# A change to a kernel

A Trainium2 kernel in raw Bass. Each change is traced through the code before it is run; then its result is given, and at the end why.

## The inputs

The reference program's inputs, by name, type and shape:

~~~text
x: float32 [32, 32, 128]
itok_B_0_8: int32 [32]
itok_B_0_2: int32 [32]
condB_tauraws: float32 [32]
cond_256: float32 [32, 32]
condB_bn2: float32 [32]
cond_1024: float32 [32, 128]
itok_B_0_7: int32 [32]
L0_cond_W1: float32 [10, 128, 32]
L0_cond_b1: float32 [10, 32]
L0_cond_W2: float32 [10, 32, 128]
L0_cond_b2: float32 [10, 128]
L0_cond_gamma: float32 [10, 128]
L0_cond_beta: float32 [10, 128]
L0_ffn_w_router: float32 [128, 16]
L0_ffn_w_fc: float32 [16, 128, 64]
L0_ffn_w_gate: float32 [16, 128, 64]
L0_ffn_w_proj: float32 [16, 64, 128]
L1_cond_W1: float32 [128, 32]
L1_cond_b1: float32 [32]
L1_cond_v: float32 [32]
L1_ffn_Wg: float32 [128, 8]
L1_ffn_W1: float32 [8, 128, 512]
L1_ffn_b1: float32 [8, 512]
L1_ffn_W2: float32 [8, 512, 128]
L1_ffn_b2: float32 [8, 128]
L2_cond_tau_ctx: float32 []
L2_cond_Wg: float32 [128, 256]
L2_cond_bg: float32 [128]
L2_cond_Wn1: float32 [32, 128]
L2_cond_bn1: float32 [32]
L2_cond_Wsoma: float32 [128, 128]
L2_cond_bsoma: float32 [128]
L2_cond_Wtemp: float32 [128, 128]
L2_cond_btemp: float32 [128]
L2_cond_Wout: float32 [128, 128]
L2_cond_gamma: float32 [128]
L2_cond_beta: float32 [128]
L2_ffn_U1: float32 [128, 32]
L2_ffn_V1: float32 [32, 512]
L2_ffn_b1: float32 [512]
L2_ffn_U2: float32 [512, 32]
L2_ffn_V2: float32 [32, 128]
L2_ffn_b2: float32 [128]
L3_cond_weight: float32 [8, 128, 128]
L3_cond_bias: float32 [8, 128]
L3_ffn_router_w: float32 [8, 128]
L3_ffn_gate_w: float32 [8, 128, 256]
L3_ffn_gate_b: float32 [8, 256]
L3_ffn_up_w: float32 [8, 128, 256]
L3_ffn_up_b: float32 [8, 256]
L3_ffn_down_w: float32 [8, 256, 128]
L3_ffn_down_b: float32 [8, 128]
~~~

## The kernel

This version passes the check below. Parts that the changes do not touch are left out, as marked.

~~~python
from contextlib import ExitStack
import concourse.bass as bass
from concourse import mybir
F32 = mybir.dt.float32
F32R = mybir.dt.float32r
BF16 = mybir.dt.bfloat16
I32 = mybir.dt.int32
U32 = mybir.dt.uint32
ALU = mybir.AluOpType
ACT = mybir.ActivationFunctionType
X_AXIS = mybir.AxisListType.X
P = 128
B, S, C = 32, 32, 128
N = B * S
TILES = N // P
BPT = P // S
HALF = 512
HALVES = N // HALF
LANGS, ADIM = 10, 32
# ... lines 20 to 22 left out
E1, FF1 = 8, 512
FCH1 = FF1 // P
TOP1 = N * 2 // E1
RANK_PARTS = P // E1
DENSE1 = 2
SLOT_TILES = TOP1 // P
SPARSE1 = E1 - DENSE1
ROW1 = C + E1
BOUND = 128.0
ROUNDS = 8
# ... lines 33 to 61 left out
PACKS = {
    "early": [("pidx", 1), ("eps", 1)],
    "l0_w1": [("w1", LANGS * ADIM), ("b1", 3)],
    "consts": [("ident", P), ("eye32", 32), ("tri_batch", P), ("ones_batch", P), ("tri_all", P),
               ("same_expert", P), ("mask_pre", 32), ("mask_post", 32),
               ("mask_cloze", 32), ("counts", 3), ("iota16", E0), ("iota8", E3),
               ("steps", ROUNDS), ("eye8", 8), ("batch_in_tile", BPT), ("parity", 2), ("lo_w", 1), ("lo_x", 1),
               ("slot_row", 2)],
# ... lines 70 to 76 stand in the diff
    "l2_all": [("wg_x", C), ("wg_ctx", C), ("bg", 1), ("wn1", HN2), ("bn1", 1), ("wn2", P), ("bn2", 1),
               ("wtemp", C), ("btemp", 1), ("wsoma", C),
               ("bsoma", 1), ("wout", C), ("gamma", 1), ("beta", 1), ("u1", P), ("v1", FF2),
               ("b1", FCH2), ("u2", FCH2 * RK2), ("v2", C), ("b2", 1)],
    "l3_small": [("cbias", C), ("router", E3), ("gate_b", E3 * FCH3), ("up_b", E3 * FCH3), ("down_b", C)],
# ... lines 82 to 85 left out
WIDTH = {pack: sum(w for _, w in fields) for pack, fields in PACKS.items()}
# ... lines 87 to 90 left out
def program(nc, dram, out):
    ctx = ExitStack()
    with ctx:
        def sb(name, shape, dt=F32):
            return ctx.enter_context(nc.sbuf_tensor(name, shape, dt))
        def sem(name):
            return ctx.enter_context(nc.semaphore(name))
        psum = ctx.enter_context(nc.psum_tensor("psum", [P, 8, HALF], F32))
# ... lines 99 to 103 left out
        def field(pack, name):
            at = 0
            for f, w in PACKS[pack]:
                if f == name:
                    return packs[pack][:, at:at + w]
                at += w
            raise KeyError(name)
        ident, eye32, pidx = field("consts", "ident"), field("consts", "eye32"), field("early", "pidx")
        x_tok = sb("x_tok", [P, TILES, C])
# ... lines 113 to 116 left out
        loaded = {name: sem("loaded_" + name) for name in list(WIDTH) + ["ids", "types", "x_ch", "x_ch2", "x_tok"]}
# ... lines 118 to 123 left out
        same_expert_h = sb("same_expert_h", [P, P], BF16)
        ones_h = sb("ones_h", [P, P], BF16)
        ones_f = sb("ones_f", [P, P])
# ... lines 127 to 132 stand in the diff
        mask_add = sb("mask_add", [P, TILES, S])
        mask_tmp = sb("mask_tmp", [P, TILES, S])
# ... lines 135 to 140 left out
        with nc.sbuf_tensor("big", [P, 8 * N], F32) as big:
            pass
        with nc.sbuf_tensor("put_0", [P, SLOT_TILES, N], F32R) as put_0, \
                nc.sbuf_tensor("put_1", [P, SLOT_TILES, N], F32R) as put_1, \
                nc.sbuf_tensor("hid_s", [P, FCH1, TOP1], F32) as hid_s, \
                nc.sbuf_tensor("x_s", [P, 2, 2, TOP1], F32R) as x_s, \
                nc.sbuf_tensor("y_s", [P, 2, 2, SLOT_TILES, C], F32R) as y_s:
            pass
        put1 = (put_0, put_1)
        TURN_BANKS = (2, 5)
# ... lines 151 to 158 left out
        with nc.sbuf_tensor("three", [P, 3 * N], F32) as three:
# ... lines 160 to 162 left out
        x_lo = sb("x_lo", [P, N], F32R)
        ad_hid = three[:, :].rearrange("p (k n) -> p k n", k=3)
        with nc.sbuf_tensor("res0", [P, TILES, C], F32) as res0:
            pass
        x_hi = sb("x_hi", [P, N], F32R)
# ... lines 168 to 171 left out
        with nc.sbuf_tensor("c0", [P, TILES, C], F32) as c0, \
                nc.sbuf_tensor("c0_ch", [P, N], F32) as c0_ch, \
                nc.sbuf_tensor("lg", [P, TILES, E0], F32) as lg:
            pass
        rows_out = sb("rows_out", [P, TILES, ROW1])
        pos_rows_b = sb("pos_rows_b", [P, 2, N], BF16)
# ... lines 178 to 193 left out
        with nc.sbuf_tensor("comb", [P, TILES, 2, E0, CAP], F32) as comb, \
                nc.sbuf_tensor("comb_t", [P, TILES, P], F32) as comb_t:
            pass
        x_rows = sb("x_rows", [P, SPARSE1 * SLOT_TILES, ROW1])
        under_comb = sb("under_comb", [P, 2 * N - SPARSE1 * SLOT_TILES * ROW1])
        slot_in = quarter[0].rearrange("p (e t i c) -> p e t i c", e=E0, t=TILES, i=BPT)
        silu0 = quarter[1][0:H0, :]
        hid0 = quarter[2][0:H0, :]
        disp = quarter[2][:, 0:TILES * SLOTS].rearrange("p (t e c) -> p t e c", t=TILES, e=E0)
# ... lines 203 to 210 stand in the diff
        half_row = WIDTH["l0_small"] // 2
        lang_all = big[:, 0:TILES * half_row].rearrange("p (t c) -> p t c", t=TILES)
# ... lines 213 to 228 left out
        choice_ready = sem("choice_ready")
        rank_ready = sem("rank_ready")
# ... lines 231 to 249 left out
        with nc.sbuf_tensor("soft_e", [P, TILES, S], F32) as soft_e:
# ... lines 251 to 253 left out
        gate1 = sb("gate1", [P, TILES, E1])
        chosen = sb("chosen", [P, TILES, E1])
        pos = sb("pos", [P, TILES, E1])
        rmax = sb("rmax", [P, TILES])
        rden = sb("rden", [P, TILES])
        pool_ch = sb("pool_ch", [P, N])
        xtok_pre = sem("xtok_pre")
        xtok_ready = sem("xtok_ready")
        attn_ready = sem("attn_ready")
        attn_done = sem("attn_done")
        spread_ready = sem("spread_ready")
        softt_ready = sem("softt_ready")
# ... lines 266 to 273 stand in the diff
        hits = sb("hits", [P, 1])
        enough_h = sb("enough_h", [P, 1], BF16)
        thr_d = sb("thr_d", [E1, 2, E1])
        ltok = sb("ltok", [P, TILES, E1])
# ... lines 278 to 283 left out
        gate1_t = sb("gate1_t", [E1, N])
        hid = big[:, :].rearrange("p (a k n) -> p a k n", a=2, k=FCH1)
        lrow_done = sem("lrow_done")
        ltok_ready = sem("ltok_ready")
        enough_ready = sem("enough_ready")
        count_ready = sem("count_ready")
        sig1_ready = sem("sig1_ready")
        gate1_ready = sem("gate1_ready")
        ptokt_ready = sem("ptokt_ready")
        ptok_ready = sem("ptok_ready")
        rows_stored = sem("rows_stored")
        pos_stored = sem("pos_stored")
        posrow_loaded = [sem("posrow_loaded_%d" % n) for n in range(3)]
        index_ready = sem("index_ready")
        xrows_loaded = [sem("xrows_loaded_%d" % n) for n in range(3)]
        xst_ready = sem("xst_ready")
        xshi_ready = sem("xshi_ready")
        xslo_ready = sem("xslo_ready")
        pos_ready = sem("pos_ready")
        experts_t = sem("experts_t")
        experts_done = sem("experts_done")
# ... lines 305 to 315 left out
        hid1_ready = sem("hid1_ready")
        y1_ready = sem("y1_ready")
        y1_used = sem("y1_used")
# ... lines 319 to 345 left out
        traces = pool_ch
        temporal = traces
        def batch_half(ap, h):
# ... lines 349 to 354 stand in the diff
        low_hi = x_hi
        low_w = x_lo
# ... lines 357 to 414 left out
        def _(sp):
            sp.dma_start(ids_i[:, :], dram["ids"]).then_inc(loaded["ids"], 16)
            sp.dma_start(x_ch[:, 0:HALF], dram["x_ch"][:, 0:HALF]).then_inc(loaded["x_ch"], 16)
            for name in ("l0_w1", "early"):
                sp.dma_start(packs[name][:, :], dram[name]).then_inc(loaded[name], 16)
            sp.dma_start(x_ch[:, HALF:N], dram["x_ch"][:, HALF:N]).then_inc(loaded["x_ch2"], 16)
            for name in ("l0_small", "l2_decay"):
                sp.dma_start(packs[name][:, :], dram[name]).then_inc(loaded[name], 16)
            sp.dma_start(x_tok[:, :, :], dram["x"].rearrange("(t p) c -> p t c", p=P)).then_inc(loaded["x_tok"], 16)
            sp.dma_start(packs["consts"][:, :], dram["consts"]).then_inc(loaded["consts"], 16)
            sp.dma_start(types_i[:, :], dram["types"]).then_inc(loaded["types"], 16)
            for h in range(HALVES):
                sp.wait_ge(rows_loaded[h], 64)
            for name in ("l0_gatefc", "l0_proj", "l1_small"):
                sp.dma_start(packs[name][:, :], dram[name]).then_inc(loaded[name], 16)
            for name in ("l1_w1", "l1_w2", "l2_all", "l3_small", "l3_down"):
                sp.dma_start(packs[name][:, :], dram[name]).then_inc(loaded[name], 16)
# ... lines 432 to 446 stand in the diff
                subject = sp.value_load(ids_i[0:1, 2 * B + b:2 * B + b + 1], min_val=0, max_val=SUBJ - 1)
                sp.dma_start(subj_w[:, b, :], dram["subj_w"][bass.ds(subject, 1), :, :].rearrange("a h o -> (a h) o")
                             ).then_inc(subj_loaded, 16)
            out_v = out.rearrange("b s c -> (b s) c").rearrange("(t p) c -> p t c", p=P)
            for h in range(HALVES):
                sp.wait_ge(y3_used, 2 * E3 + h + 1)
                sp.dma_start(out_v[:, 4 * h:4 * h + 4, :], x_tok[:, 4 * h:4 * h + 4, :]).then_inc(stored, 16)
            sp.wait_ge(stored, 32)
        @block.gpsimd
        def _(pool):
            steps = [0]
            def chain(ins):
                steps[0] += 1
                ins.then_inc(pool_step, 1)
                pool.wait_ge(pool_step, steps[0])
# ... lines 462 to 469 left out
            for h in range(HALVES):
                tiles = slice(4 * h, 4 * h + 4)
# ... lines 472 to 477 left out
                nc.gpsimd.tensor_copy(dst[:, :], field("consts", name))
# ... lines 479 to 484 left out
            def split1(e):
                if e == 0:
                    pool.wait_ge(loaded["l1_w1"], 16)
                    pool.wait_ge(adapt_ready, 2)
                if 2 <= e < 2 + DENSE1:
                    pool.wait_ge(up1_ready, (e - 1) * FCH1 * HALVES)
                elif e >= 2:
                    pool.wait_ge(ups_ready, 2 * (e - 1 - DENSE1))
                split(e % 2, 0, field("l1_w1", "w1")[:, e * FF1:(e + 1) * FF1]).then_inc(w_split, 1)
# ... lines 494 to 506 left out
                                              bc(field("consts", "batch_in_tile"), 1, LAG_GROUP * C // 4), ALU.mult))
# ... lines 508 to 517 left out
            for k, name in enumerate(("mask_pre", "mask_post", "mask_cloze")):
# ... lines 519 to 525 left out
                nc.gpsimd.tensor_tensor(mask_tmp[:, :, :], mask, sel, ALU.mult)
# ... lines 527 to 532 stand in the diff
            chain(nc.gpsimd.memset(decay[:, :], 1.0))
# ... lines 534 to 538 left out
            for g in range(1, STEPS2 // LAG_GROUP):
# ... lines 540 to 559 stand in the diff
            pool.wait_ge(mod_ready, 2)
            nc.gpsimd.tensor_tensor(mod_fade.rearrange("p j (b s) -> p j b s", s=STEPS2),
                                    mod[0:D2, 0:HALF].rearrange("p (j b s) -> p j b s", b=8, s=STEPS2),
                                    bc(bc(fade[0:D2, :], 1, 8), 1, 4), ALU.mult).then_inc(faded_ready, 1)
            for turn, i in enumerate(POOL_STEPS):
# ... lines 565 to 583 left out
        def _(pe):
# ... lines 585 to 721 left out
            for h in range(HALVES):
                pe.wait_ge((poolch_act, poolch_dve)[h], 1)
                mm(psum[:, 4 + h, :], field("l1_small", "router"), pool_ch[:, h * HALF:(h + 1) * HALF],
                   start=True, stop=True).then_inc(attn_ready, 1)
            units = [(e, k, h) for e in range(DENSE1) for k in range(FCH1) for h in range(HALVES)]
            UNITS = FCH1 * HALVES
            def up1(u):
                e, k, h = units[u]
                if u >= 3:
                    pe.wait_ge(hid1_ready, u - 2)
# ... lines 732 to 760 stand in the diff
                elif r == 4:
# ... lines 762 to 779 stand in the diff
                    last = mm(psum[:, bank, (t + 1) * E1:TILES * E1].rearrange("p (a e) -> p a e", e=E1),
                              ones_h[:, :], bc(flags_h[:, t * E1:(t + 1) * E1], 1, TILES - 1 - t), start=False,
# ... lines 782 to 813 stand in the diff
                    last = tr(psum[:, TURN_BANKS[n % 2], s * P:(s + 1) * P], x_rows[:, n * SLOT_TILES + s, 0:C], ident)
                last.then_inc(xst_ready, 1)
            def ups1(n):
                e = DENSE1 + n
                pe.wait_ge(w_split, e + 1)
                pe.wait_ge(xshi_ready, n + 1)
                if n == 0:
                    pe.wait_ge(y1_used, 2)
                for k in range(FCH1):
                    if k % 2 == 0 and n >= 1:
                        pe.wait_ge(hids_ready, FCH1 * (n - 1) + k + 2)
                    dst = psum[:, 3 + k // 2, (k % 2) * TOP1:(k % 2 + 1) * TOP1]
                    w = slice(k * P, (k + 1) * P)
                    mm(dst, w_lo[:, e % 2, w], x_s[:, n % 2, 0, :], start=True, stop=False)
                    mm(dst, w_hi[:, e % 2, w], x_s[:, n % 2, 0, :], start=False, stop=False)
                    if k == 0:
                        pe.wait_ge(xslo_ready, n + 1)
                    last = mm(dst, w_hi[:, e % 2, w], x_s[:, n % 2, 1, :], start=False, stop=True)
                    if k % 2 == 1:
                        last.then_inc(ups_ready, 1)
            def downs1(n):
                e = DENSE1 + n
                if n >= 2:
                    pe.wait_ge(ysplit_ready, n - 1)
                pe.wait_ge(hids_ready, FCH1 * (n + 1))
                for s in range(SLOT_TILES):
                    for k in range(FCH1):
                        at = (e * FCH1 + k) * C
                        last = mm(psum[:, OUT_BANKS[n % 2], s * C:(s + 1) * C], hid_s[:, k, s * P:(s + 1) * P],
                                  field("l1_w2", "w2")[:, at:at + C], start=(k == 0), stop=(k == FCH1 - 1))
                last.then_inc(ys_ready, 1)
            def scatter1(n):
                pe.wait_ge(ysplit_ready, n + 1)
                pe.wait_ge(put_ready, n + 1)
                for h in range(HALVES):
                    for s in range(SLOT_TILES):
                        at = max(s * P, h * HALF)
                        end = min(s * P + N - P, (h + 1) * HALF)
                        for part in range(2):
                            last = mm(psum[:, h, at - h * HALF:end - h * HALF], y_s[:, n % 2, part, s, :],
                                      put1[n % 2][:, s, at:end], start=False,
                                      stop=(n == SPARSE1 - 1 and s == SLOT_TILES - 1 and part == 1))
                    if n == SPARSE1 - 1:
                        last.then_inc(x2t_ready, 1)
                    elif h == 1:
                        last.then_inc(put_used, 1)
            pe.wait_ge(loaded["l2_all"], 16)
            def others1(h):
                if h == 0:
                    pe.wait_ge(experts_done, 4)
                    pe.wait_ge(y1_used, 4)
                mm(psum[:, h, :], field("l1_small", "b2")[0:E1, :], gate1_t[:, h * HALF:(h + 1) * HALF],
# ... lines 866 to 881 stand in the diff
            halves = [slice(h * HALF, (h + 1) * HALF) for h in range(HALVES)]
            for h, cols in enumerate(halves):
# ... lines 884 to 1081 left out
        def _(act):
# ... lines 1083 to 1096 left out
                nc.scalar.activation(std[:, tiles], bn_m[:, tiles, 1], ACT.Sqrt, bias=field("early", "eps")
                                     ).then_inc(std_ready, 1)
# ... lines 1099 to 1136 left out
            halves = [slice(h * HALF, (h + 1) * HALF) for h in range(HALVES)]
            for h, cols in enumerate(halves):
                act.wait_ge(attn_ready, h + 1)
                nc.scalar.activation(attn[:, cols], psum[0:ADIM, 4 + h, :], ACT.Tanh,
                                     bias=field("l1_small", "b1c")[0:ADIM, :]).then_inc(attn_done, 1)
            for h in range(HALVES):
                act.wait_ge(xtok_pre, h + 1)
                nc.scalar.activation(x_tok[:, 4 * h:4 * h + 4, :], psum[:, h, :].rearrange("p (t c) -> p t c", c=C),
                                     ACT.Copy).then_inc(xtok_ready, 1)
# ... lines 1146 to 1148 left out
            nc.scalar.activation(pool_ch[:, halves[0]].rearrange("p (t i s) -> p i t s", t=4, i=BPT),
                                 psum[:, BPT:2 * BPT, 0:P].rearrange("p i (t s) -> p i t s", s=S), ACT.Copy
                                 ).then_inc(poolch_act, 1)
            for h, cols in enumerate(halves):
                act.wait_ge((poolch_act, poolch_dve)[h], 1)
# ... lines 1154 to 1177 stand in the diff
                    act.wait_ge(ups_ready, 2 * (n - 1))
# ... lines 1179 to 1185 stand in the diff
                    if k == 0 and n >= 1:
                        act.wait_ge(ys_ready, n)
# ... lines 1188 to 1202 stand in the diff
                nc.scalar.activation(x_ch[:, cols], psum[:, h, :], ACT.Copy).then_inc(x2ch_ready, 1)
            act.wait_ge(net_pre, 2)
            act.wait_ge(net_ready, 1)
            nc.scalar.activation(net, psum[0:2 * HN2, 4, :], ACT.Gelu, bias=net_b).then_inc(net_ready, 1)
# ... lines 1207 to 1211 left out
            for h, cols in enumerate(halves):
                act.wait_ge(wg_pre, h + 1)
                nc.scalar.activation(gated[:, cols], psum[:, h, :], ACT.Sigmoid, bias=l2("bg")).then_inc(wg_ready, 1)
# ... lines 1215 to 1238 left out
                nc.scalar.activation(std[:, tiles], bn_m[:, tiles, 1], ACT.Sqrt, bias=field("early", "eps")
                                     ).then_inc(std_ready, 1)
# ... lines 1241 to 1285 left out
        def _(dve):
# ... lines 1287 to 1289 left out
            def chain(ins):
                steps[0] += 1
                ins.then_inc(dve_step, 1)
                dve.wait_ge(dve_step, steps[0])
# ... lines 1294 to 1417 left out
            tt(soft[:, :, :], soft[:, :, :], bc(rmax[:, :], 2, S), ALU.subtract).then_inc(rest_ready, 1)
# ... lines 1419 to 1424 left out
                                soft_e[:, :, :].rearrange("p t s -> p (t s)")).then_inc(softt_ready, 1)
# ... lines 1426 to 1450 stand in the diff
            ts(thr_d[:, 1, :], eye8, best_end[0:E1, :], None, ALU.mult).then_inc(enough_ready, 1)
            dve.wait_ge(count_ready, 9)
            low_end = bc(psum[:, 6, 0:E1], 1, TILES)
            tt(sure[:, :, :], ltok[:, :, :], bc(psum[:, 6, E1:2 * E1], 1, TILES), ALU.is_ge)
# ... lines 1455 to 1459 left out
            nc.vector.tensor_copy(tied_h[:, :], tied[:, :, :].rearrange(flat)).then_inc(choice_ready, 1)
            dve.wait_ge(rank_ready, 2)
# ... lines 1462 to 1466 left out
            nc.vector.tensor_copy(chosen_h[:, :], chosen[:, :, :].rearrange(flat)).then_inc(choice_ready, 1)
            dve.wait_ge(sig1_ready, 1)
            tt(gate1[:, :, :], chosen[:, :, :], sig1, ALU.mult).then_inc(gate1_ready, 1)
            dve.wait_ge(rank_ready, 3)
# ... lines 1471 to 1491 stand in the diff
                    cols = slice(s * P, s * P + N - P)
                    last = ts(put1[n % 2][:, s, cols], pos_rows[n][:, cols], field("consts", "slot_row")[:, s:s + 1],
# ... lines 1494 to 1527 stand in the diff
            nc.vector.tensor_copy(net_w[HN2:2 * HN2, :], field("l2_all", "wn2")[0:HN2, :])
# ... lines 1529 to 1697 left out
def layouts(inputs):
    import numpy as np
    f = {k: np.asarray(v) for k, v in inputs.items()}
    def rows(a, n=P):
        a = np.asarray(a)
        return np.concatenate([a, np.zeros((n - a.shape[0],) + a.shape[1:], a.dtype)]) if a.shape[0] < n else a
# ... lines 1704 to 1715 left out
    w2 = rows(f["L0_cond_W2"].reshape(lang_ff, C), 3 * P)
    fields = {
        "early": {"far": rows(np.where(own, 0.0, FAR)), "pidx": p[:, None], "eps": np.full((P, 1), EPS)},
        "l0_w1": {"w1": kmajor(f["L0_cond_W1"]), "b1": cols(rows(f["L0_cond_b1"].reshape(-1), 3 * P))},
        "consts": {
# ... lines 1721 to 1726 left out
            "iota16": np.tile(np.arange(E0) - E0, (P, 1)), "iota8": np.tile(np.arange(E3) - E3, (P, 1)),
# ... lines 1728 to 1733 left out
        "l0_small": {
            "table": rows(np.concatenate([f["L0_cond_b2"], f["L0_cond_gamma"], f["L0_cond_beta"]], 1)),
            "w2": chunked(w2), "router": f["L0_ffn_w_router"],
        },
        "l0_gatefc": {"gatefc": kmajor(np.concatenate([f["L0_ffn_w_gate"], f["L0_ffn_w_fc"]], 2))},
        "l0_proj": {"proj": rows(kmajor(f["L0_ffn_w_proj"]))},
# ... lines 1740 to 1746 stand in the diff
        "l2_decay": {
            "blend": np.tile(f["cond_1024"].T, (1, 4)), "taus": col(np.tile(f["condB_tauraws"].reshape(-1), 4)),
            "tau_ctx": np.tile(f["L2_cond_tau_ctx"].reshape(1, 1), (P, 1)),
        },
        "l2_all": {
# ... lines 1752 to 1756 left out
            "u1": np.tile(f["L2_ffn_U1"], (1, 4)), "v1": np.tile(f["L2_ffn_V1"], (4, 1)), "b1": cols(f["L2_ffn_b1"]),
# ... lines 1758 to 1767 left out
    arrays = {}
    for pack, names in PACKS.items():
# ... lines 1770 to 1781 stand in the diff
    arrays["subj_w"] = np.ascontiguousarray(f["L3_cond_weight"].transpose(0, 2, 1))
    return arrays
def kernel(**inputs):
    import concourse.bacc as bacc
    from concourse.bass_utils import run_bass_kernel_spmd
    arrays = layouts(inputs)
# ... lines 1788 to 1794 left out
~~~

## The check

Each version is built for the chip and then run in the instruction-level simulator with its race detector on. The run must end, and the outputs must be finite and agree with the reference within bounds. A version can fail by a data race, a semaphore race, a deadlock, NaN or inf, wrong values, a read of memory that it has not written, or a refusal by the build. The simulator fills memory that was never written with NaN and refuses most reads of bytes that still belong to an earlier tile.

## Change 1, to the kernel above

~~~diff
--- before.py
+++ after.py
@@ -70,7 +70,8 @@
     "l0_small": [("table", 3 * C), ("w2", 3 * C), ("router", E0)],
     "l0_gatefc": [("gatefc", E0 * 2 * H0)],
     "l0_proj": [("proj", E0 * C)],
-    "l1_small": [("w1c", ADIM), ("b1c", 1), ("v", 1), ("router", P), ("b1", E1 * FCH1), ("b2", C)],
+    "l1_small": [("w1c", ADIM), ("b1c", 1), ("v", 1), ("router", P), ("b1", E1 * FCH1), ("b2", C),
+                 ("slot_no", TOP1)],
     "l1_w1": [("w1", E1 * FF1)],
     "l1_w2": [("w2", E1 * FCH1 * C)],
     "l2_decay": [("blend", P), ("taus", 1), ("tau_ctx", 1)],
@@ -127,6 +128,8 @@
         ids_f = sb("ids_f", [P, 3 * B])
         types_f = sb("types_f", [P, TILES])
         lang_h = sb("lang_h", [LANGS, N], BF16)
+        with nc.sbuf_tensor("xt_lo", [P, TILES, C], F32R) as xt_lo:
+            pass
         low_rows = sb("low_rows", [P, N])
         subj_b = sb("subj_b", [SUBJ, B])
         type_sel = sb("type_sel", [P, 3, TILES])
@@ -203,8 +206,10 @@
         slot_ch = quarter[3].rearrange("p (t i e c) -> p t i e c", t=TILES, i=BPT, e=E0)
         with nc.sbuf_tensor("slot_out", [P, B // 2, C], F32) as slot_out:
             pass
+        with nc.sbuf_tensor("first_hot", [P, TILES, TOP1], F32R) as first_hot:
+            pass
         pos_rows_a = sb("pos_rows_a", [P, 4, N], BF16)
-        pos_rows = [pos_rows_a[:, n, :] for n in range(4)] + [pos_rows_b[:, n, :] for n in range(2)]
+        pos_rows = [pos_rows_a[:, 0, :]] + [pos_rows_b[:, n, :] for n in range(2)] + [pos_rows_a[:, n, :] for n in (1, 2, 3)]
         pos_t = lang_h[0:E1, :]
         slot_want = sb("slot_want", [P, 8], BF16)
         slot_index = sb("slot_index", [P, SPARSE1, 8], U32)
@@ -266,8 +271,12 @@
         pooled_ready = sem("pooled_ready")
         poolch_act = sem("poolch_act")
         poolch_dve = sem("poolch_dve")
-        lrow = slot_out[:, 0:TILES, :].rearrange("p q c -> p (q c)")
-        above_row = slot_out[:, TILES:2 * TILES, :].rearrange("p q c -> p (q c)")
+        lrow = slot_out[0:E1, 0:TILES, :].rearrange("p q c -> p (q c)")
+        above_row = pos_rows_b[:, 0, :].rearrange("p (a n) -> p a n", a=2)
+        slot_no_h = sb("slot_no_h", [P, TOP1], BF16)
+        xt_hi = x_hi[:, :].rearrange("p (t c) -> p t c", c=C)
+        first_sig = sb("first_sig", [P, TILES, 2], F32R)
+        first_gate = sb("first_gate", [P, SLOT_TILES])
         thr = sb("thr", [P, 1])
         best_thr = sb("best_thr", [P, 1])
         best_end = sb("best_end", [P, 1])
@@ -349,6 +358,10 @@
             return ap[:, :].rearrange("p (a n) -> p a n", a=2)[:, :, h * N // 4:(h + 1) * N // 4]
         def in_piece(ap, first, last):
             return ap.rearrange("p (q r) -> p q r", r=STEPS2)[:, :, first:last]
+        def slot_gate(n, s):
+            if n == 0:
+                return first_gate[:, s:s + 1]
+            return x_rows[:, n * SLOT_TILES + s, C + DENSE1 + n:C + DENSE1 + n + 1]
         tgate = res0[:, :, :].rearrange("p t c -> p (t c)")
         ynorm = c0
         y_ch = c0_ch
@@ -432,15 +445,17 @@
             sp.wait_ge(proj_ready, 4)
             for name in ("l3_gate", "l3_up"):
                 sp.dma_start(packs[name][:, :], dram[name]).then_inc(loaded[name], 16)
-            sp.wait_ge(ptok_ready, HALVES)
+            sp.wait_ge(ptok_ready, 2 * HALVES)
             sp.wait_ge(sig1_ready, 1)
             sp.dma_start(rows_dram.rearrange("(t p) c -> p t c", p=P), rows_out[:, :, :]).then_inc(rows_stored, 16)
             sp.wait_ge(experts_done, 2)
             sp.dma_start(pos_dram, pos_t[:, :]).then_inc(pos_stored, 16)
             sp.wait_ge(pos_stored, 16)
-            for n in range(SPARSE1):
+            for n in list(range(1, SPARSE1)) + [0]:
+                if n == 3:
+                    sp.wait_ge(rank_ready, 4)
                 sp.dma_start(pos_rows[n], pos_dram[DENSE1 + n:DENSE1 + n + 1, :].to_broadcast([P, N])
-                             ).then_inc(posrow_loaded[min(n, 2)], 16)
+                             ).then_inc(posrow_loaded[n - 1 if n in (1, 2) else 2], 16)
             sp.wait_ge(loaded["ids"], 16)
             sp.wait_ge(ups_ready, 2 * SPARSE1)
             for b in range(B):
@@ -527,6 +542,8 @@
                 chain(nc.gpsimd.tensor_scalar(seen_tmp[:, :], type_sel[:, k, :], count, None, ALU.mult))
                 nc.gpsimd.tensor_tensor(mask_add[:, :, :], mask_add[:, :, :], mask_tmp[:, :, :], ALU.add)
                 chain(nc.gpsimd.tensor_tensor(seen[:, :], seen[:, :], seen_tmp[:, :], ALU.add))
+            pool.wait_ge(loaded["l1_small"], 16)
+            nc.gpsimd.tensor_copy(slot_no_h[:, :], field("l1_small", "slot_no"))
             nc.gpsimd.memset(mask_tmp[:, :, :], 0.0).then_inc(consts_ready, 1)
             split1(0)
             split1(1)
@@ -540,20 +557,19 @@
                 lags(g)
             split1(2)
             def gather_rows(n):
-                pool.wait_ge(index_ready, n + 1)
-                if n >= 3:
+                pool.wait_ge(index_ready, n)
+                if n >= 4:
                     pool.wait_ge(xst_ready, n - 2)
                 for s in range(SLOT_TILES):
                     nc.gpsimd.indirect_dma_start(
                         x_rows[:, n * SLOT_TILES + s, :], None, rows_dram,
-                        bass.IndirectOffsetOnAxis(ap=slot_index[:, n, s:s + 1], axis=0)).then_inc(xrows_loaded[n % 3], 16)
+                        bass.IndirectOffsetOnAxis(ap=slot_index[:, n, s:s + 1], axis=0)).then_inc(xrows_loaded[(n - 1) % 3], 16)
             split1(3)
             pool.wait_ge(rows_stored, 16)
-            gather_rows(0)
-            gather_rows(1)
-            for n in range(2, SPARSE1):
+            for n in range(1, SPARSE1):
                 gather_rows(n)
-                split1(n + DENSE1)
+                if n >= 2:
+                    split1(n + DENSE1)
             pool.wait_ge(loaded["l2_all"], 16)
             pool.wait_ge(ysplit_ready, SPARSE1)
             negated_split(v1_w[:, :], field("l2_all", "v1"), field("consts", "lo_w")).then_inc(lagw_ready, 1)
@@ -732,29 +748,29 @@
                 if k == 0 and h == 0:
                     pe.wait_ge(w_split, e + 1)
                 mm_split(psum[:, u % 3, :], e % 2, k * P, slice(h * HALF, (h + 1) * HALF)).then_inc(up1_ready, 1)
-            def down1(e, h, pair):
-                bank = (3 if e == 0 else 0) + h
-                if pair == 0:
+            DOWN_BANKS = ((3, 4), (0, 1))
+            def down1(e, t):
+                h = t // 4
+                if t == 0:
                     pe.wait_ge(hid1_ready, (e + 1) * UNITS)
-                for t in range(4 * h + 2 * pair, 4 * h + 2 * pair + 2):
-                    for k in range(FCH1):
-                        at = (e * FCH1 + k) * C
-                        last = mm(psum[:, bank, (t % 4) * C:(t % 4 + 1) * C], hid[:, e, k, t * P:(t + 1) * P],
-                                  field("l1_w2", "w2")[:, at:at + C], start=(k == 0), stop=(k == FCH1 - 1))
-                if pair == 1:
+                for k in range(FCH1):
+                    at = (e * FCH1 + k) * C
+                    last = mm(psum[:, DOWN_BANKS[e][h], (t % 4) * C:(t % 4 + 1) * C], hid[:, 1 - e, k, t * P:(t + 1) * P],
+                              field("l1_w2", "w2")[:, at:at + C], start=(k == 0), stop=(k == FCH1 - 1))
+                if t % 4 == 3:
                     last.then_inc(y1_ready, 1)
             pe.wait_ge(xhi_ready, 2)
             pe.wait_ge(xlo_ready, 2)
             up1(0)
             pe.wait_ge(lrow_done, 2)
             for t in range(TILES):
-                last = tr(psum[:, 6, t * E1:(t + 1) * E1], lrow[0:E1, t * P:(t + 1) * P], ident[0:E1, 0:E1])
+                last = tr(psum[:, 7, t * E1:(t + 1) * E1], lrow[0:E1, t * P:(t + 1) * P], ident[0:E1, 0:E1])
             last.then_inc(ltok_ready, 1)
             up1(1)
-            pe.wait_ge(lrow_done, 3)
             for r in range(ROUNDS):
                 pe.wait_ge(enough_ready, r + 1)
-                mm(psum[:, 6, 0:1], same_expert_h[:, :], enough_h[:, :], start=True, stop=True).then_inc(count_ready, 1)
+                mm(psum[:, 6, 0:1], same_expert_h[:, :], enough_h[:, :], start=True, stop=True
+                   ).then_inc(count_ready, 1)
                 if r < 4:
                     for u in range(3 * r + 2, 3 * r + 5):
                         up1(u)
@@ -762,18 +778,33 @@
                     up1(14)
                     up1(15)
                     pe.wait_ge(loaded["l1_w2"], 16)
+                elif r == 5:
+                    for t in range(TILES):
+                        if t % 4 == 0:
+                            pe.wait_ge(hid1_ready, 14 + t // 4)
+                        last = tr(psum[:, 1 + t // 4, (t % 4) * P:(t % 4 + 1) * P],
+                                  pool_ch[:, t * P:(t + 1) * P], ident)
+                        if t % 4 == 3:
+                            last.then_inc(ptokt_ready, 1)
+                    down1(0, 0)
+                elif r == 6:
+                    down1(0, 1)
+                    down1(0, 2)
                 else:
-                    if r == 5:
-                        for t in range(TILES):
-                            last = tr(psum[:, (5, 7)[t // 4], (t % 4) * P:(t % 4 + 1) * P],
-                                      pool_ch[:, t * P:(t + 1) * P], ident)
-                            if t % 4 == 3:
-                                last.then_inc(ptokt_ready, 1)
-                    down1(0, (r - 5) // 2, (r - 5) % 2)
-            pe.wait_ge(enough_ready, 9)
+                    pe.wait_ge(hid1_ready, 16)
+                    for t in range(TILES):
+                        if t == 4:
+                            pe.wait_ge(lrow_done, 3)
+                            pe.wait_ge(sig1_ready, 1)
+                        last = tr(psum[:, (0, 7)[t // 4], (t % 4) * P:(t % 4 + 1) * P],
+                                  x_lo[:, t * P:(t + 1) * P].bitcast(F32), ident)
+                        if t % 4 == 3:
+                            last.then_inc(ptokt_ready, 1)
+                    down1(0, 3)
+            pe.wait_ge(enough_ready, ROUNDS + 1)
             mm(psum[:, 6, 0:2 * E1], ones_f[0:E1, :], thr_d[:, :, :].rearrange("p a e -> p (a e)"), start=True,
                stop=True).then_inc(count_ready, 1)
-            down1(0, 1, 1)
+            down1(0, 4)
             def ranks(bank, flags_h):
                 mm(psum[:, bank, 0:TILES * E1], tri_all_h[:, :], flags_h[:, :], start=True, stop=False)
                 for t in range(TILES - 1):
@@ -782,32 +813,49 @@
                               stop=(t == TILES - 2))
                 return last
             pe.wait_ge(choice_ready, 3)
-            pe.wait_ge(ptok_ready, 2)
+            pe.wait_ge(ptok_ready, 6)
             ranks(7, tied_h)
             for t in range(TILES):
                 last = mm(psum[:, 7, HALF - E1:HALF], ones_h[:, :], sure_h[:, t, :], start=(t == 0),
                           stop=(t == TILES - 1))
             last.then_inc(rank_ready, 1)
-            down1(1, 0, 0)
+            down1(0, 5)
             pe.wait_ge(choice_ready, 4)
             ranks(6, chosen_h).then_inc(rank_ready, 1)
-            down1(1, 0, 1)
+            down1(0, 6)
             pe.wait_ge(pos_ready, 1)
             for t in range(TILES):
                 last = tr(psum[0:E1, 5 + t // 4, (t % 4) * P:(t % 4 + 1) * P], pos[:, t, :], ident)
                 if t % 4 == 3:
                     last.then_inc(experts_t, 1)
-            down1(1, 1, 0)
-            down1(1, 1, 1)
-            pe.wait_ge(gate1_ready, 1)
-            for t in range(TILES):
-                if t == 4:
-                    pe.wait_ge(experts_done, 1)
-                last = tr(psum[0:E1, (7, 5)[t // 4], (t % 4) * P:(t % 4 + 1) * P], gate1[:, t, :], ident)
-                if t % 4 == 3:
-                    last.then_inc(experts_t, 1)
+            down1(0, 7)
+            def first_slots():
+                pe.wait_ge(ptok_ready, 6)
+                for part, src in enumerate((xt_hi, xt_lo)):
+                    for t in range(TILES):
+                        if part == 0:
+                            pe.wait_ge(pos_ready, t + 2)
+                        last = mm(psum[:, (TURN_BANKS[0], 1)[part], 0:TOP1], src[:, t, :], first_hot[:, t, :],
+                                  start=(t == 0), stop=(t == TILES - 1))
+                last.then_inc(xst_ready, 1)
+            def first_gates():
+                pe.wait_ge(lrow_done, 4)
+                for s in range(SLOT_TILES):
+                    for t in range(TILES):
+                        last = mm(psum[:, 7, 2 * s:2 * s + 2], first_hot[:, t, s * P:(s + 1) * P], first_sig[:, t, :],
+                                  start=(t == 0), stop=(t == TILES - 1))
+                last.then_inc(rank_ready, 1)
+            def gate_rows():
+                pe.wait_ge(gate1_ready, 1)
+                pe.wait_ge(choice_ready, 5)
+                for t in range(TILES):
+                    if t == 4:
+                        pe.wait_ge(experts_done, 1)
+                    last = tr(psum[0:E1, (7, 5)[t // 4], (t % 4) * P:(t % 4 + 1) * P], gate1[:, t, :], ident)
+                    if t % 4 == 3:
+                        last.then_inc(experts_t, 1)
             def turn_slots(n):
-                pe.wait_ge(xrows_loaded[n % 3], 16 * SLOT_TILES * (n // 3 + 1))
+                pe.wait_ge(xrows_loaded[(n - 1) % 3], 16 * SLOT_TILES * ((n - 1) // 3 + 1))
                 if n >= 2:
                     pe.wait_ge(xslo_ready, n - 1)
                 for s in range(SLOT_TILES):
@@ -866,16 +914,28 @@
                    start=True, stop=False)
                 for t in range(4 * h, 4 * h + 4):
                     mm(psum[:, h, (t % 4) * P:(t % 4 + 1) * P], x_tok[:, t, :], ident, start=False, stop=False)
+            first_slots()
+            first_gates()
+            ups1(0)
+            gate_rows()
+            for t in range(0, 4):
+                down1(1, t)
+            downs1(0)
+            for t in range(4, TILES):
+                down1(1, t)
+            pe.wait_ge(experts_done, 4)
+            turn_slots(1)
+            ups1(1)
+            turn_slots(2)
             others1(0)
             others1(1)
-            turn_slots(0)
-            turn_slots(1)
-            for n in range(SPARSE1):
+            scatter1(0)
+            downs1(1)
+            for n in range(2, SPARSE1):
                 ups1(n)
-                if n >= 1 and n + 1 < SPARSE1:
+                if n + 1 < SPARSE1:
                     turn_slots(n + 1)
-                if n >= 1:
-                    scatter1(n - 1)
+                scatter1(n - 1)
                 downs1(n)
             scatter1(SPARSE1 - 1)
             l2 = lambda name: field("l2_all", name)
@@ -1154,24 +1214,33 @@
                 nc.scalar.activation(x_hi[:, cols], pool_ch[:, cols], ACT.Copy).then_inc(xhi_ready, 1)
             units = [(e, k, h) for e in range(DENSE1) for k in range(FCH1) for h in range(HALVES)]
             UNITS = FCH1 * HALVES
-            act.wait_ge(lrow_done, 3)
-            nc.scalar.activation(rows_out[:, :, C:ROW1], ltok[:, :, :], ACT.Sigmoid).then_inc(sig1_ready, 1)
+            for h, cols in enumerate(halves):
+                act.wait_ge(attn_ready, h + 3)
+                nc.scalar.activation(lrow[:, cols], psum[0:E1, 4 + h, :], ACT.Copy).then_inc(lrow_done, 1)
+            act.wait_ge(ltok_ready, 1)
+            nc.scalar.activation(rows_out[:, :, C:ROW1], psum[:, 7, 0:TILES * E1].rearrange("p (t e) -> p t e", e=E1),
+                                 ACT.Sigmoid).then_inc(sig1_ready, 1)
+            act.wait_ge(sig1_ready, 1)
+            nc.scalar.activation(first_sig[:, :, 0:1], rows_out[:, :, C + DENSE1:C + DENSE1 + 1], ACT.Copy
+                                 ).then_inc(sig1_ready, 1)
             for u, (e, k, h) in enumerate(units):
                 act.wait_ge(up1_ready, u + 1)
-                nc.scalar.activation(hid[:, e, k, halves[h]], psum[:, u % 3, :], ACT.Gelu,
+                nc.scalar.activation(hid[:, 1 - e, k, halves[h]], psum[:, u % 3, :], ACT.Gelu,
                                      bias=field("l1_small", "b1")[:, e * FCH1 + k:e * FCH1 + k + 1]
                                      ).then_inc(hid1_ready, 1)
             for h in range(HALVES):
                 tiles = slice(4 * h, 4 * h + 4)
-                src = psum[:, (5, 7)[h], :].rearrange("p (t c) -> p t c", c=C)
+                src = psum[:, 1 + h, :].rearrange("p (t c) -> p t c", c=C)
                 act.wait_ge(ptokt_ready, h + 1)
                 nc.scalar.activation(rows_out[:, tiles, 0:C], src, ACT.Copy).then_inc(ptok_ready, 1)
+                nc.scalar.activation(xt_hi[:, tiles, :], src, ACT.Copy).then_inc(ptok_ready, 1)
+            for h in range(HALVES):
+                act.wait_ge(ptokt_ready, h + 3)
+                nc.scalar.activation(xt_lo[:, 4 * h:4 * h + 4, :], psum[:, (0, 7)[h], :].rearrange("p (t c) -> p t c", c=C),
+                                     ACT.Copy).then_inc(ptok_ready, 1)
             for h, cols in enumerate(halves):
                 act.wait_ge(experts_t, h + 1)
                 nc.scalar.activation(pos_t[0:E1, cols], psum[0:E1, 5 + h, :], ACT.Copy).then_inc(experts_done, 1)
-            for h, cols in enumerate(halves):
-                act.wait_ge(experts_t, h + 3)
-                nc.scalar.activation(gate1_t[:, cols], psum[0:E1, (7, 5)[h], :], ACT.Copy).then_inc(experts_done, 1)
             def slots_hi(n):
                 act.wait_ge(xst_ready, n + 1)
                 if n >= 2:
@@ -1179,7 +1248,6 @@
                 nc.scalar.activation(x_s[:, n % 2, 0, :], psum[:, TURN_BANKS[n % 2], 0:TOP1], ACT.Copy
                                      ).then_inc(xshi_ready, 1)
             slots_hi(0)
-            slots_hi(1)
             for n in range(SPARSE1):
                 for k in range(FCH1):
                     act.wait_ge(ups_ready, 2 * n + k // 2 + 1)
@@ -1188,15 +1256,23 @@
                     at = (DENSE1 + n) * FCH1 + k
                     nc.scalar.activation(hid_s[:, k, :], psum[:, 3 + k // 2, (k % 2) * TOP1:(k % 2 + 1) * TOP1],
                                          ACT.Gelu, bias=field("l1_small", "b1")[:, at:at + 1]).then_inc(hids_ready, 1)
-                if n >= 1 and n + 1 < SPARSE1:
+                if n == 0:
+                    for h, cols in enumerate(halves):
+                        act.wait_ge(experts_t, h + 3)
+                        nc.scalar.activation(gate1_t[:, cols], psum[0:E1, (7, 5)[h], :], ACT.Copy).then_inc(experts_done, 1)
+                elif n + 1 < SPARSE1:
                     slots_hi(n + 1)
                 act.wait_ge(ys_ready, n + 1)
+                if n == 0:
+                    act.wait_ge(choice_ready, 5)
                 if n >= 2:
                     act.wait_ge(put_used, n - 1)
                 for s in range(SLOT_TILES):
-                    gate = x_rows[:, n * SLOT_TILES + s, C + DENSE1 + n:C + DENSE1 + n + 1]
+                    gate = slot_gate(n, s)
                     nc.scalar.activation(y_s[:, n % 2, 0, s, :], psum[:, OUT_BANKS[n % 2], s * C:(s + 1) * C],
                                          ACT.Copy, scale=gate).then_inc(yhi_ready, 1)
+                if n == 0:
+                    slots_hi(1)
             l2 = lambda name: field("l2_all", name)
             for h, cols in enumerate(halves):
                 act.wait_ge(x2t_ready, h + 1)
@@ -1426,25 +1502,31 @@
             dve.wait_ge(pooled_ready, 2)
             nc.vector.tensor_copy(pool_ch[:, HALF:2 * HALF].rearrange("p (t i s) -> p i t s", t=4, i=BPT),
                                   psum[:, 0:BPT, 0:P].rearrange("p i (t s) -> p i t s", s=S)).then_inc(poolch_dve, 1)
+            nc.vector.tensor_copy(slot_want[:, 0:SLOT_TILES], field("consts", "slot_row"))
+            nc.vector.memset(slot_want[:, SLOT_TILES:8], -1.0)
+            nc.vector.memset(best_thr[:, :], -BOUND)
+            chain(ts(thr[:, :], field("consts", "steps")[:, 0:1], -BOUND, None, ALU.add))
             for h in range(HALVES):
                 cols = slice(h * HALF, (h + 1) * HALF)
                 dve.wait_ge(xhi_ready, h + 1)
                 tt(x_lo[:, cols], pool_ch[:, cols], x_hi[:, cols].bitcast(F32), ALU.subtract).then_inc(xlo_ready, 1)
-            nc.vector.tensor_copy(slot_want[:, 0:SLOT_TILES], field("consts", "slot_row"))
-            nc.vector.memset(slot_want[:, SLOT_TILES:8], -1.0)
-            nc.vector.memset(best_thr[:, :], -BOUND)
-            for h in range(HALVES):
-                dve.wait_ge(attn_ready, h + 3)
-                ts(lrow[:, h * HALF:(h + 1) * HALF], psum[:, 4 + h, :], -BOUND, None, ALU.max).then_inc(lrow_done, 1)
-            dve.wait_ge(ltok_ready, 1)
-            nc.vector.tensor_copy(ltok[:, :, :].rearrange(flat), psum[:, 6, 0:TILES * E1]).then_inc(lrow_done, 1)
+            dve.wait_ge(lrow_done, 2)
             for r in range(ROUNDS):
                 width = 2 * BOUND / 16.0 ** (r + 1)
-                chain(tt(thr[:, :], best_thr[:, :], field("consts", "steps")[:, r:r + 1], ALU.add))
-                chain(ts(above_row[:, :], lrow[:, :], thr[:, :], None, ALU.is_ge, ALU.add, accum_out=hits[:, :]))
+                chain(ts(above_row, psum[:, 4:6, :], thr[:, :], None, ALU.is_ge, ALU.add, accum_out=hits[:, :]))
                 ts(enough_h[:, :], hits[:, :], float(TOP1), None, ALU.is_ge).then_inc(enough_ready, 1)
+                if r == 1:
+                    dve.wait_ge(sig1_ready, 1)
+                    ts(ltok[:, :, :].rearrange(flat), psum[:, 7, 0:TILES * E1], -BOUND, None, ALU.max
+                       ).then_inc(lrow_done, 1)
+                if r == 3:
+                    dve.wait_ge(sig1_ready, 2)
+                    tt(first_sig[:, :, 1:2], rows_out[:, :, C + DENSE1:C + DENSE1 + 1], first_sig[:, :, 0:1].bitcast(F32),
+                       ALU.subtract).then_inc(lrow_done, 1)
                 dve.wait_ge(count_ready, r + 1)
                 chain(stt(best_thr[:, :], psum[:, 6, 0:1], width, best_thr[:, :], ALU.mult, ALU.add))
+                if r + 1 < ROUNDS:
+                    chain(tt(thr[:, :], best_thr[:, :], field("consts", "steps")[:, r + 1:r + 2], ALU.add))
             chain(ts(best_end[:, :], best_thr[:, :], width, None, ALU.add))
             eye8 = field("consts", "eye8")[0:E1, :]
             ts(thr_d[:, 0, :], eye8, best_thr[0:E1, :], None, ALU.mult)
@@ -1471,21 +1553,27 @@
             tt(pos[:, :, :].rearrange(flat), psum[:, 6, 0:TILES * E1], chosen[:, :, :].rearrange(flat), ALU.mult
                ).then_inc(pos_ready, 1)
             dve.wait_ge(pos_ready, 1)
+            for t in range(TILES):
+                ts(first_hot[:, t, :], slot_no_h[:, :], pos[:, t, DENSE1:DENSE1 + 1], None, ALU.is_equal).then_inc(pos_ready, 1)
             dve.wait_ge(gate1_ready, 1)
-            def output1(e):
-                for h in range(HALVES):
-                    dve.wait_ge(y1_ready, 2 * e + h + 1)
-                    if e >= 1:
-                        dve.wait_ge(y1_used, 2 * (e - 1) + h + 1)
-                    bank = (3 if e == 0 else 0) + h
-                    for t in range(4 * h, 4 * h + 4):
-                        last = stt(x_tok[:, t, :], psum[:, bank, (t % 4) * C:(t % 4 + 1) * C], gate1[:, t, e:e + 1],
-                                   x_tok[:, t, :], ALU.mult, ALU.add)
-                    last.then_inc(y1_used, 1)
+            def output1(e, h):
+                dve.wait_ge(y1_ready, 2 * e + h + 1)
+                if e >= 1:
+                    dve.wait_ge(y1_used, 2 * (e - 1) + h + 1)
+                bank = (3 if e == 0 else 0) + h
+                for t in range(4 * h, 4 * h + 4):
+                    last = stt(x_tok[:, t, :], psum[:, bank, (t % 4) * C:(t % 4 + 1) * C], gate1[:, t, e:e + 1],
+                               x_tok[:, t, :], ALU.mult, ALU.add)
+                last.then_inc(y1_used, 1)
             def find_slots(n):
-                dve.wait_ge(posrow_loaded[min(n, 2)], 16 if n < 2 else 16 * (SPARSE1 - 2))
+                if n in (1, 2):
+                    dve.wait_ge(posrow_loaded[n - 1], 16)
+                else:
+                    dve.wait_ge(posrow_loaded[2], 16 * (SPARSE1 - 2))
                 nc.vector.max_index(slot_index[:, n, :], slot_want[:, :], pos_rows[n]).then_inc(index_ready, 1)
             def make_put(n):
+                if n == 0:
+                    dve.wait_ge(posrow_loaded[2], 16 * (SPARSE1 - 2))
                 if n >= 2:
                     dve.wait_ge(put_used, n - 1)
                 for s in range(SLOT_TILES):
@@ -1494,34 +1582,44 @@
                               None, ALU.is_equal)
                 last.then_inc(put_ready, 1)
             def slots_lo(n):
+                if n == 0:
+                    dve.wait_ge(xst_ready, 1)
+                    nc.vector.tensor_copy(x_s[:, 0, 1, :], psum[:, 1, 0:TOP1]).then_inc(xslo_ready, 1)
+                    return
                 dve.wait_ge(xshi_ready, n + 1)
                 tt(x_s[:, n % 2, 1, :], psum[:, TURN_BANKS[n % 2], 0:TOP1], x_s[:, n % 2, 0, :].bitcast(F32),
                    ALU.subtract).then_inc(xslo_ready, 1)
             def gated_rest(n):
                 dve.wait_ge(yhi_ready, SLOT_TILES * (n + 1))
                 for s in range(SLOT_TILES):
-                    gate = x_rows[:, n * SLOT_TILES + s, C + DENSE1 + n:C + DENSE1 + n + 1]
+                    gate = slot_gate(n, s)
                     last = stt(y_s[:, n % 2, 1, s, :], psum[:, OUT_BANKS[n % 2], s * C:(s + 1) * C], gate,
                                y_s[:, n % 2, 0, s, :].bitcast(F32), ALU.mult, ALU.subtract)
                 last.then_inc(ysplit_ready, 1)
-            output1(0)
-            output1(1)
-            find_slots(0)
+            output1(0, 0)
+            output1(0, 1)
+            slots_lo(0)
+            dve.wait_ge(rank_ready, 4)
+            red(first_gate[:, :], psum[:, 7, 0:2 * SLOT_TILES].rearrange("p (s a) -> p s a", a=2), X_AXIS, ALU.add
+                ).then_inc(choice_ready, 1)
             find_slots(1)
+            output1(1, 0)
+            dve.wait_ge(choice_ready, 5)
+            gated_rest(0)
+            find_slots(2)
+            output1(1, 1)
             make_put(0)
-            slots_lo(0)
             slots_lo(1)
-            find_slots(2)
             find_slots(3)
             make_put(1)
-            for n in range(SPARSE1):
-                if n + 4 < SPARSE1:
-                    find_slots(n + 4)
-                if n >= 1 and n + 1 < SPARSE1:
+            for n in range(1, SPARSE1):
+                if n + 3 < SPARSE1:
+                    find_slots(n + 3)
+                if n + 1 < SPARSE1:
                     slots_lo(n + 1)
                 gated_rest(n)
-                if n + 2 < SPARSE1:
-                    make_put(n + 2)
+                if n + 1 < SPARSE1:
+                    make_put(n + 1)
             halves = [slice(h * HALF, (h + 1) * HALF) for h in range(HALVES)]
             dve.wait_ge(loaded["l2_all"], 16)
             nc.vector.tensor_copy(net_w[0:HN2, :], field("l2_all", "wn2")[0:HN2, :])
@@ -1740,7 +1838,7 @@
         "l1_small": {
             "w1c": f["L1_cond_W1"], "b1c": col(f["L1_cond_b1"]), "v": col(f["L1_cond_v"]),
             "router": np.tile(f["L1_ffn_Wg"], (1, RANK_PARTS)), "b1": cols(f["L1_ffn_b1"]),
-            "b2": rows(f["L1_ffn_b2"]),
+            "b2": rows(f["L1_ffn_b2"]), "slot_no": np.tile(1 + np.arange(TOP1), (P, 1)),
         },
         "l1_w1": {"w1": kmajor(f["L1_ffn_W1"])},
         "l1_w2": {"w2": chunked(f["L1_ffn_W2"])},
@@ -1770,12 +1868,11 @@
         parts = [np.asarray(fields[pack][name]) for name, _ in names]
         for (name, width), part in zip(names, parts):
             assert part.shape == (P, width), (pack, name, part.shape)
-        if pack in ("early", "consts"):
+        if pack in ("early", "consts", "l1_small"):
             parts = [np.asarray(part, np.float32) for part in parts]
         arrays[pack] = np.ascontiguousarray(np.concatenate(parts, 1))
     ids = np.concatenate([f["itok_B_0_8"], f["itok_B_0_2"], f["itok_B_0_7"]])
     arrays["ids"] = np.ascontiguousarray(np.tile(ids[None, :], (P, 1)))
-    arrays["slot_no"] = np.tile(1 + np.arange(TOP1, dtype=np.float32), (P, 1))
     arrays["types"] = np.ascontiguousarray(np.repeat(f["itok_B_0_2"].reshape(TILES, BPT), S, axis=1).T)
     arrays["x"] = np.ascontiguousarray(f["x"].reshape(N, C))
     arrays["x_ch"] = np.ascontiguousarray(f["x"].reshape(N, C).T)
~~~

### Trace

1. Hunks in order.
- `l1_small` gains `slot_no` (256 columns).
- `xt_lo` is placed over `low_rows`, and `first_hot` over `pos_rows_a`. The `pos_rows` list is permuted.
- `lrow` shrinks to 8 partitions, and `above_row` becomes a BF16 view of `pos_rows_b`. `slot_no_h`, `xt_hi` (over `x_hi`), `first_sig` and `first_gate` are new, as is `slot_gate`.
- SP: `ptok_ready` wait is 4, row order is 1..5 then 0, and there is a `rank_ready` 4 wait.
- Pool: copies `slot_no_h` and gathers only n=1..5.
- PE: `down1` per tile, new transposes in banks 1, 2, 0, 7, then `first_slots`, `first_gates`, `gate_rows` and a new tail order.
- ACT: `lrow`, sigmoid from bank 7, `hid[:, 1 - e]`, `xt_hi`/`xt_lo`, later `gate1_t`.
- DVE: threshold rounds read banks 4 and 5, plus `first_hot` and a new expert order.
- Host: `slot_no` moves into the pack.

2. Overlays. `slot_out` is 16·128·4 = 8192 B, `first_hot` 8·256·4 = 8192 B and `pos_rows_a` 4·1024·2 = 8192 B, so all three coincide. Does `first_hot` overwrite live `lrow`? Its only reader is the PE transpose before `ltok_ready`. DVE writes `first_hot` after `count_ready` 9, later in PE order. Do the row DMAs overwrite `first_hot`? Rows 3, 4, 5, 0 are in `pos_rows_a`, and SP waits `rank_ready` 4 at n==3. Rows 1 and 2 go to `pos_rows_b`. `rank_ready` reaches 2 and 3 with the two rankings (DVE waits those values), so `first_gates`, after `first_slots` in PE order, gives 4. Closed.

3. `hid` overlay. Half a=0 is bytes 0..16383 (`put_0`, `put_1`); a=1 holds `hid_s`, `x_s`, `y_s` up to 28672. Expert 0 now sits in a=1. The first `x_s` write waits `xst_ready` 1, after `down1(0, 7)` in PE order. The Trainium skill's TensorE page states that matmuls complete in program order, so those reads are over. Expert 1 sits in a=0. `make_put(0)` follows `output1(1, 1)`, which waits `y1_ready` 4, the end of `down1(1, 7)`. Safe.

4. Can the rounds read logits from banks 4 and 5 throughout? ACT copies them first, and DVE waits `lrow_done` 2. PE then uses banks 0..2 for `up1`, 6 for counts and 3 for `down1(0, 0..3)`. Bank 4 is next written by `down1(0, 4)`, after `enough_ready` 9, which follows the last chained read. Bank 5 waits for `pos_ready` 1. No collision. The view `[P, 2, 512]` matches on both sides; hits accumulate into fp32 `hits`, while the BF16 output is only 0/1.

5. Thresholds. Round 0 uses steps[0]-128; each round ends with best + steps[r+1] for r<7, the same values as before. Dropping the clamp on `lrow` changes no count if thresholds exceed -128; `ltok` is still clamped. The step values are in omitted lines.

6. Bank 7. PE transposes `lrow`, ACT's sigmoid reads it, and DVE waits `sig1_ready` 1 before `ltok`. At r==7 PE waits `lrow_done` 3 and `sig1_ready` 1 before overwriting. `lrow_done` is ACT 1, 2, then DVE 3, 4, and DVE had waited for 2, so no increments interchange. `ranks(7)` waits `ptok_ready` 6. `first_gates` comes after `pos_ready`, so DVE has consumed the ranks. `gate_rows` waits `choice_ready` 5, the DVE reduction of bank 7.

7. Banks 1, 2, 0. At r==5, t=0 waits `hid1_ready` 14 (u=13, bank 1) and t=4 waits 15 (u=14, bank 2). At r==7 the wait is 16 (u=15, bank 0). `first_slots` writes banks 2 and 1 after `ptok_ready` 6. Could `down1(1, 4)` overwrite bank 1 before `slots_lo(0)`? `ups1(0)` waits `xslo_ready` 1 in between, so it cannot.

8. `xt_hi` over `x_hi`: ACT writes it after the loop over `units`, whose last wait is `up1_ready` 16, so every split matmul has read `x_hi`. `x_lo` is still whole for the r==7 transpose. `xt_lo` over `low_rows` is 4096 B on 4096 B; accesses to `low_rows` are left out.

9. Values of the first expert. `slot_no` 1..256 is exact in BF16 and `pos` is an inclusive rank times chosen, so unchosen tokens give 0 and match nothing. Output is `[C, 256]`: hi part in bank 2, lo part in bank 1, one start each. For gates, s=0 and s=1 each start in bank 7 at different columns. The second `first_mm` clears bits and not data, per the Trainium skill's PSUM page, and group s=0 is finished. Summing the pair gives hi+lo, in the `[P, 2]` layout that `slot_gate` reads. PE waits `lrow_done` 4 for `first_sig`; ACT waits `choice_ready` 5 for `first_gate`. The tensors and one-hot operands are F32R, with even moving counts.

10. `slot_no_h`: Pool waits for the pack and copies; the following memset carries `consts_ready`. SP's load waits only on `rows_loaded`, whose issuer is left out. Can a later Pool instruction finish before the copy is done? GpSimd is FIFO per Q7 core, and the memset signals when all eight finish, so the copy is complete.

11. Gathers use semaphore (n-1)%3: n=1,4 on 0; 2,5 on 1; 3 on 2. Gather 4 waits `xst_ready` 2, reached by `turn_slots(1)`, which had already waited 32. Gather 5 waits 3 likewise. `posrow_loaded[2]` takes rows 3, 4, 5, 0 = 64 and only 64 is awaited. No partial-count race.

12. Is there a cycle at the start? `ups1(0)` needs `w_split` 3 and `y1_used` 2. DVE gives the latter from `output1(0, *)`, after `down1(0, 7)`. `gate_rows` needs the reduction, available before `find_slots(1)`. `down1(1, 0..3)` frees `output1(1, 0)`. `downs1(0)` needs `hids_ready` 4, and ACT produces that before waiting `experts_t` 3, 4. `turn_slots(1)` needs gather 1, from `find_slots(1)`. DVE `gated_rest(0)` needs `yhi_ready` 2 from ACT after `ys_ready` 1, all issued earlier by PE. Then `find_slots(2)`, `make_put(0)`, `slots_lo(1)`: `xshi_ready` 2 comes after `turn_slots(1)`. It moves.

13. Middle trip n=2: `ups1(2)` needs `w_split` 5, from `split1(4)` after gather 2 and `ups_ready` 2. `turn_slots(3)` needs gather 3, index 3 from `find_slots(3)` before the loop. `scatter1(1)` needs `put_ready` 2 and `ysplit_ready` 2. Last trip n=5: `split1(7)` waits `ups_ready` 8, met by `ups1(3)`; `make_put(5)` waits `put_used` 4, met by `scatter1(3)`. No cycle.

14. Does `downs1(0)` hit unread data in its output bank? Banks 0, 1 are scatter, 3, 4 ups, 2, 5 turn, leaving 6 and 7. `OUT_BANKS` is left out. If its first entry is 6, ACT's bank 6 read precedes `hids_ready` 4 in FIFO order. If it were 7, `gate1_t` would still be unread. The printed lines do not decide this. `downs1(1)` comes after `experts_done` 4 either way.

15. Space grows by about 1024+512+64+32 B; the total cannot be formed.

16. Weighing: no printed line shows a fault. The riskiest new access is the DMA of rows over `first_hot`, closed by `sp.wait_ge(rank_ready, 4)`. Residual risks are the first `OUT_BANKS` entry, the hidden `low_rows` uses and the BF16 output beside an accumulator. The forecast is a pass.

Verdict before the run: it passes the check (chance of passing: 77 in 100).

### Result

The version passed the check.

## Why change 1 passed

A near version failed with a data race:

~~~text
RaceCondition: Single-core race (core 0)
READ(pos_rows_a) without proper synchronization with prior op WRITE(pos_rows_a) that updates posrow_loaded_2 to 64, but this READ only waited on posrow_loaded_2 >= 0. The prior op is SDMA packets on HWDGE queue of SP (qSPDynamicHW) engines 0,1,2,3,4,5,6,7,8,9,10,11,12,13,14,15 (#27 on engine 0).
Prior Instruction I-87 :  SP DMACopy out=[dt.bfloat16@pos_rows_a_set:[[4096, 128], [1, 1024]]] in=[dt.bfloat16@slot_of_token_set+2048:[[0, 128], [1, 1024]]] queue=qSPDynamicHW mode=Copy oob_is_err=True cce_op=AluOpType.bypass single_packet=False ant_dge_precooked=True  update:S[posrow_loaded_2]+=16
[cut]
~~~

From that version to this one:

~~~diff
--- before.py
+++ after.py
@@ -1573,4 +1573,6 @@
                 nc.vector.max_index(slot_index[:, n, :], slot_want[:, :], pos_rows[n]).then_inc(index_ready, 1)
             def make_put(n):
+                if n == 0:
+                    dve.wait_ge(posrow_loaded[2], 16 * (SPARSE1 - 2))
                 if n >= 2:
                     dve.wait_ge(put_used, n - 1)
~~~

`make_put(0)` is the easiest place to break. The change keeps `pos_rows[0]` at `pos_rows_a[:, 0, :]`, drops the call `find_slots(0)` that used to wait for its load, and loads it last: `for n in list(range(1, SPARSE1)) + [0]`, on `posrow_loaded[2]` with rows 3, 4 and 5. Of the `find_slots` calls, DVE runs only `find_slots(1)` and `find_slots(2)` before `make_put(0)`. These wait on `posrow_loaded[0]` and `posrow_loaded[1]`; `find_slots(3)`, the next waiter on `posrow_loaded[2]`, comes later. The line that holds it is `dve.wait_ge(posrow_loaded[2], 16 * (SPARSE1 - 2))` under `if n == 0`. It waits for 64, the sum of four DMAs of 16, so no partial count can satisfy it.

The near version differs only by that wait. Its message names the write I-87, which brings `posrow_loaded_2` to 64, and a READ(pos_rows_a) that waited for 0. The source offset 2048 is row 2 of 1024, `DENSE1 + 0`, so the write is the load of row 0. The reader is cut off; likely it is the `ts` in `make_put(0)`.

The rule, that a read must be ordered after the DMA's completion, which its full count shows, comes from the message and from the Trainium skill's DMA page. The overlay with `first_hot` is held by `sp.wait_ge(rank_ready, 4)`; a version without it was not run.

On a chip. No chip run of this version is shown, and a pass in the simulator leaves that open.

The trace in hindsight. The forecast was right. Step 11 came nearest: it counted rows 3, 4, 5 and 0 as 64 and saw that only 64 is awaited. It never quoted the wait in `make_put(0)` or noted that `find_slots(3)` comes after it, and step 12 lists `make_put(0)` without its row load. Step 16 named the DMA over `first_hot` as the riskiest access, a real hazard rightly closed, but not the one the near run exposes. The pass settles for the checker the doubts on the first `OUT_BANKS` entry, the unseen `low_rows` uses, the BF16 output beside an accumulator, and space. Steps 5, 8, 14 and 15 touched left-out lines and said so or left the sum open.

To carry over. When a change reorders DMA loads and regroups their semaphores, find the first reader of each loaded buffer in its engine's order and check that it, or an earlier instruction there, waits for the full count of that load's semaphore, or for an increment that another engine issued after such a wait.
